# Conditioned four-layer network with gated weights, LoRA and routed experts

A Trainium2 kernel in raw Bass, and a series of changes to it. Each change is traced through the code, then its result is given.

For each of four batches the kernel mixes eight masked weight matrices, applies a LoRA layer, runs one routed gated expert, and then sums shared and top-2 routed experts onto the activations. Every fp32 operand is split into a high and a low float32r part, and TensorE forms three products per pair in PSUM. After a lead-in for batch 0, each pass streams the hidden units of one batch and, except the last, interleaves the preparation of the next. Weight chunks pass through the five `raw` buffers and the split units through the five-slot ring or the resident `shared_h` and `shared_l`, while hidden tiles rotate through four buffers. The sync queue loads weights, ScalarE makes activations and most high parts, the Vector engine makes low parts, the other high parts and products, and counting semaphores order them all.

## The inputs

The reference program's inputs, by name, type and shape:

~~~text
x: float32 [4, 512, 256]
cond_8: float32 [4, 8]
L0_cond_weight: float32 [8, 256, 256]
L0_cond_mask: float32 [256, 256]
L0_cond_bias: float32 [256]
L1_cond_W_base: float32 [256, 256]
L1_cond_b_base: float32 [256]
L1_cond_As: float32 [8, 16, 256]
L1_cond_Bs: float32 [8, 256, 16]
L2_cond_W_up: float32 [8, 512, 256]
L2_cond_b_up: float32 [8, 512]
L2_cond_W_gate: float32 [8, 512, 256]
L2_cond_b_gate: float32 [8, 512]
L2_cond_W_down: float32 [8, 256, 512]
L2_cond_b_down: float32 [8, 256]
L3_cond_skill_gate: float32 [8, 256, 1024]
L3_cond_skill_up: float32 [8, 256, 1024]
L3_cond_skill_down: float32 [8, 1024, 256]
L3_cond_shared_gate: float32 [256, 1024]
L3_cond_shared_up: float32 [256, 1024]
L3_cond_shared_down: float32 [1024, 256]
~~~

## The kernel

This version passes the check below.

~~~python
from contextlib import ExitStack
import concourse.bass as bass
from concourse import mybir
ALU = mybir.AluOpType
ACT = mybir.ActivationFunctionType
AX = mybir.AxisListType
F32 = mybir.dt.float32
F32R = mybir.dt.float32r
U32 = mybir.dt.uint32
P = 128
B, T, D = 4, 512, 256
KD = D // P
G = 8
H2 = 512
H3 = 1024
TOP_K = 2
W_SCALE = 1.0 / 12
LORA_SCALE = 32.0 / 16
RANK = 16
LIN0 = KD * P
DOWN0 = 2 * KD * P
UNIT = DOWN0 + D
CHUNK = 2
U2 = H2 // P
U3 = H3 // P
C2, C3 = U2 // CHUNK, U3 // CHUNK
RAW = 5
RING = 5
LAG = 2
HID = 4
STREAM = (
    [("shared", i) for i in range(U3)] + [("expert", i) for i in range(U3 + U3 // 2)]
    + [("layer2", i) for i in range(U2)] + [("expert", i) for i in range(U3 + U3 // 2, 2 * U3)]
)
LAST_STREAM = [s for s in STREAM if s[0] != "layer2"]
SLOTS = len(STREAM)
STREAMED = U3 + U2 + U3
CHUNKS = STREAMED // CHUNK
assert STREAMED % RING == 0 and CHUNKS % RAW == 0 and SLOTS % HID == 0
OWN_X = 5
AT_COPY_X = 0
AT_LOAD_X = 3
AT_X0 = 5
AT_B, AT_EFF, AT_L0, AT_L1 = 2, 7, 9, 13
W0_AT = {1: range(0, 1), 2: range(1, 3), 3: range(3, 5), 4: range(5, 7), 5: range(7, 9), 6: range(9, G + 3)}
AT_L2_END = STREAM.index(("layer2", U2 - 1)) + LAG + 1
C_A, C_B = 0, D
C_W = C_B + D
C_MASK = C_W + KD * D
C_BIAS0 = C_MASK + KD * D
C_BIAS1 = C_BIAS0 + KD
CONSTS = C_BIAS1 + KD
TAB = G + 1
BIAS2 = 2 * U2 + KD
def build(nc, tab, x, w0, consts, w2, bias2, w3, out):
    with ExitStack() as ctx:
        def sb(name, shape, dt=F32):
            return ctx.enter_context(nc.sbuf_tensor(name, shape, dt))
        def bank(name):
            return ctx.enter_context(nc.psum_tensor(name, [P, T], F32))
        def sem(name):
            return ctx.enter_context(nc.semaphore(name))
        tab_sb = sb("tab_sb", [P, B, TAB])
        cur = sb("cur", [P, TAB])
        ranked = sb("ranked", [P, B, G])
        expert_ids = sb("expert_ids", [P, B * G], U32)
        neg_max = sb("neg_max", [P, B])
        exps = sb("exps", [P, B, G])
        exp_sum = sb("exp_sum", [P, B])
        inv_sum = sb("inv_sum", [P, B])
        top_p = sb("top_p", [P, TOP_K, B])
        top_sum = sb("top_sum", [P, B])
        inv_top = sb("inv_top", [P, B])
        top_w = sb("top_w", [P, TOP_K, B])
        top_ws = sb("top_ws", [P, TOP_K, B])
        mix = sb("mix", [P, B, TOP_K])
        cur_mix = sb("cur_mix", [P, TOP_K])
        const_sb = sb("const_sb", [P, CONSTS])
        w0_raw = sb("w0_raw", [P, G, KD * D])
        w0_sum = sb("w0_sum", [P, KD * D])
        w0_h, w0_l = sb("w0_h", [P, KD, D], F32R), sb("w0_l", [P, KD, D], F32R)
        a_h, a_l = sb("a_h", [P, D], F32R), sb("a_l", [P, D], F32R)
        b_h, b_l = sb("b_h", [P, D], F32R), sb("b_l", [P, D], F32R)
        w1_f = sb("w1_f", [P, KD * D])
        b_f = w1_f[:, 0:D]
        w1_h, w1_l = sb("w1_h", [P, KD, D], F32R), sb("w1_l", [P, KD, D], F32R)
        bias2_sb = sb("bias2_sb", [P, BIAS2])
        x_f = sb("x_f", [P, KD, T])
        xf_h, xf_l = sb("xf_h", [P, 2, KD, T], F32R), sb("xf_l", [P, 2, KD, T], F32R)
        x_3 = sb("x_3", [P, KD, T])
        x3_h, x3_l = sb("x3_h", [P, KD, T], F32R), sb("x3_l", [P, KD, T], F32R)
        out_sb = sb("out_sb", [P, KD, T])
        raw = sb("raw", [P, RAW, CHUNK * UNIT])
        ring_h, ring_l = sb("ring_h", [P, RING, UNIT], F32R), sb("ring_l", [P, RING, UNIT], F32R)
        shared_h, shared_l = sb("shared_h", [P, U3, UNIT], F32R), sb("shared_l", [P, U3, UNIT], F32R)
        act_out = sb("act_out", [P, 2, T])
        hid_f = sb("hid_f", [P, 2, T])
        hid_h, hid_l = sb("hid_h", [P, HID, T], F32R), sb("hid_l", [P, HID, T], F32R)
        act_ps = [bank(f"act_ps{i}") for i in range(2)]
        lin_ps = [bank(f"lin_ps{i}") for i in range(2)]
        aux_ps = [bank(f"aux_ps{i}") for i in range(KD)]
        out_ps = [bank(f"out_ps{i}") for i in range(KD)]
        tab_loaded, const_loaded = sem("tab_loaded"), sem("const_loaded")
        w0_loaded = [sem(f"w0_loaded{i}") for i in range(G // 2)]
        x_moved = sem("x_moved")
        bias2_loaded = sem("bias2_loaded")
        raw_loaded = [sem(f"raw_loaded{i}") for i in range(RAW)]
        gate_step, exp_done, mix_copied = sem("gate_step"), sem("exp_done"), sem("mix_copied")
        a_high, a_split = sem("a_high"), sem("a_split")
        cur_copied, b_scaled, b_high, b_split = sem("cur_copied"), sem("b_scaled"), sem("b_high"), sem("b_split")
        w0_step = sem("w0_step")
        w1_added, w1_high, w1_split = sem("w1_added"), sem("w1_high"), sem("w1_split")
        eff_done, l0_done, l1_done, l2_half = sem("eff_done"), sem("l0_done"), sem("l1_done"), sem("l2_half")
        x_updated, x_high, x_split = sem("x_updated"), sem("x_high"), sem("x_split")
        x3_high, x3_split, x3_copied = sem("x3_high"), sem("x3_split"), sem("x3_copied")
        weight_high, weight_split = sem("weight_high"), sem("weight_split")
        act_ready, lin_ready = sem("act_ready"), sem("lin_ready")
        act_done, hid_done = sem("act_done"), sem("hid_done")
        hid_high, hid_split, down_done = sem("hid_high"), sem("hid_split"), sem("down_done")
        out_half, out_ready = sem("out_half"), sem("out_ready")
        def unit_no(b, slot):
            return b * SLOTS + (U2 + slot)
        def split_no(b, q):
            return b * STREAMED + (U2 + U3 + q)
        def update_no(b, step, k):
            return b * (3 * KD) + ((step - 1) * KD + k)
        def x_no(b, step, k):
            return b * (4 * KD) + (step * KD + k)
        def ring_pos(q):
            return (U2 + q) % RING
        def chunk_raw(first, b, j):
            return (first + j) % RAW, b * (CHUNKS // RAW) + ((first + j) // RAW + 1)
        LEAD = C2 + C3
        def product(pe, ps, w_h, w_l, m_h, m_l, first, last):
            nc.tensor.matmul(ps, w_h, m_h, start=first, stop=False)
            nc.tensor.matmul(ps, w_l, m_h, start=False, stop=False)
            return nc.tensor.matmul(ps, w_h, m_l, start=False, stop=last)
        def products_by_chunk(pe, targets, x_h, x_l, x_first):
            for k in range(KD):
                pe.wait_ge(x_high, x_first + (k + 1))
                for ps, w_h, w_l in targets:
                    nc.tensor.matmul(ps, w_h(k), x_h[:, k, :], start=k == 0, stop=False)
                    nc.tensor.matmul(ps, w_l(k), x_h[:, k, :], start=False, stop=False)
                pe.wait_ge(x_split, x_first + (k + 1))
                lasts = [nc.tensor.matmul(ps, w_h(k), x_l[:, k, :], start=False, stop=k == KD - 1)
                         for ps, w_h, w_l in targets]
            return lasts
        def first_up_products(pe, n, par, w_h, w_l, x_h, x_l, x_first, may_wait):
            if may_wait:
                pe.wait_ge(act_done, n - 1)
                pe.wait_ge(hid_done, n - 1)
            act_last, lin_last = products_by_chunk(pe, [
                (ps[par][:, :], lambda k, c=c: w_h[:, c + k * P:c + k * P + P], lambda k, c=c: w_l[:, c + k * P:c + k * P + P])
                for ps, c in ((act_ps, 0), (lin_ps, LIN0))], x_h, x_l, x_first)
            act_last.then_inc(act_ready, 1)
            lin_last.then_inc(lin_ready, 1)
        def up_products(pe, n, par, w_h, w_l, m_h, m_l, may_wait):
            if may_wait:
                pe.wait_ge(act_done, n - 1)
            for k in range(KD):
                last = product(pe, act_ps[par][:, :], w_h[:, k * P:(k + 1) * P], w_l[:, k * P:(k + 1) * P],
                               m_h[:, k, :], m_l[:, k, :], k == 0, k == KD - 1)
            last.then_inc(act_ready, 1)
            if may_wait:
                pe.wait_ge(hid_done, n - 1)
            for k in range(KD):
                c = LIN0 + k * P
                last = product(pe, lin_ps[par][:, :], w_h[:, c:c + P], w_l[:, c:c + P],
                               m_h[:, k, :], m_l[:, k, :], k == 0, k == KD - 1)
            last.then_inc(lin_ready, 1)
        def down_products(pe, n, buf, w_h, w_l, banks, first, final, half):
            pe.wait_ge(hid_split, n + 1)
            for m in range(KD):
                c = DOWN0 + m * P
                last = product(pe, banks[m][:, :], w_h[:, c:c + P], w_l[:, c:c + P],
                               hid_h[:, buf, :], hid_l[:, buf, :], first, final)
                if final and m == 0:
                    last.then_inc(half, 1)
            last.then_inc(down_done, 1)
        def effective_products(pe, b, ps):
            pe.wait_ge(b_split, b + 1)
            for m in range(KD):
                last = product(pe, ps[:, m * D:(m + 1) * D], a_h[:, m * P:(m + 1) * P], a_l[:, m * P:(m + 1) * P],
                               b_h[:, :], b_l[:, :], True, True)
            last.then_inc(eff_done, 1)
        def layer0_products(pe, b):
            pe.wait_ge(w0_step, W0_STEPS * b + W0_STEPS)
            pe.wait_ge(x_split, x_no(b, 0, KD))
            pe.wait_ge(w1_added, b + 1)
            for m in range(KD):
                for k in range(KD):
                    last = product(pe, aux_ps[m][:, :], w0_h[:, k, m * P:(m + 1) * P], w0_l[:, k, m * P:(m + 1) * P],
                                   xf_h[:, 0, k, :], xf_l[:, 0, k, :], k == 0, k == KD - 1)
                last.then_inc(l0_done, 1)
        def layer1_products(pe, b):
            pe.wait_ge(w1_split, b + 1)
            pe.wait_ge(x_updated, update_no(b, 1, KD))
            lasts = products_by_chunk(pe, [
                (aux_ps[m][:, :], lambda k, m=m: w1_h[:, k, m * P:(m + 1) * P],
                 lambda k, m=m: w1_l[:, k, m * P:(m + 1) * P]) for m in range(KD)],
                xf_h[:, 1], xf_l[:, 1], x_no(b, 1, 0))
            for last in lasts:
                last.then_inc(l1_done, 1)
        def unit_weights(kind, i, q):
            if kind == "shared":
                return shared_h[:, i, :], shared_l[:, i, :]
            return ring_h[:, ring_pos(q), :], ring_l[:, ring_pos(q), :]
        def split_places(first, b, j, u, kind, i, q):
            buf, times = chunk_raw(first, b, j)
            h, l = unit_weights(kind, i, q)
            return raw[:, buf, u * UNIT:(u + 1) * UNIT], h, l, raw_loaded[buf], times
        def split_high(act, no, places, freed):
            src, h, _, loaded, times = places
            act.wait_ge(loaded, 16 * times)
            if freed is not None:
                act.wait_ge(down_done, freed)
            nc.scalar.activation(h, src, ACT.Copy).then_inc(weight_high, 1)
        def split_low(dve, no, places):
            src, h, l, _, _ = places
            dve.wait_ge(weight_high, no + 1)
            nc.vector.tensor_tensor(l, src, h.bitcast(F32), ALU.subtract).then_inc(weight_split, 1)
        def lead_places(no):
            if no < U2:
                return split_places(0, 0, no // CHUNK, no % CHUNK, "layer2", no, no - U2)
            return split_places(0, 0, no // CHUNK, no % CHUNK, "shared", no - U2, 0)
        def ring_job(b, q, streamed):
            slot = streamed[q]
            if q < RING:
                freed = unit_no(b, 0)
            else:
                freed = unit_no(b, streamed[q - RING]) + 1
            return split_no(b, q), split_places(LEAD, b, q // CHUNK, q % CHUNK, "ring", 0, q), freed
        def unit_activation(act, n, par, kind, i, may_wait):
            act.wait_ge(act_ready, n + 1)
            if may_wait:
                act.wait_ge(hid_done, n - 1)
            if kind == "layer2":
                nc.scalar.activation(act_out[:, par, :], act_ps[par][:, :], ACT.Silu,
                                     bias=bias2_sb[:, i:i + 1]).then_inc(act_done, 1)
            else:
                nc.scalar.activation(act_out[:, par, :], act_ps[par][:, :],
                                     ACT.Gelu_apprx_tanh).then_inc(act_done, 1)
        def front_high(act, b, step, lead=False):
            for k in range(KD):
                if step:
                    act.wait_ge(x_updated, update_no(b, step, k) + 1)
                elif lead:
                    act.wait_ge(x_moved, 16)
                elif k == 0:
                    act.wait_ge(x_moved, 16 * (1 + KD) * b + 16 - 16 * KD)
                nc.scalar.activation(xf_h[:, step % 2, k, :], x_f[:, k, :], ACT.Copy).then_inc(x_high, 1)
        def scale_b(act, b):
            act.wait_ge(cur_copied, b + 1)
            nc.scalar.activation(b_f[:, :], const_sb[:, C_B:C_B + D], ACT.Copy, scale=cur[:, G:G + 1])\
                .then_inc(b_scaled, 1)
            act.wait_ge(b_scaled, b + 1)
            nc.scalar.activation(b_h[:, :], b_f[:, :], ACT.Copy).then_inc(b_high, 1)
        def high_w1(act, b):
            act.wait_ge(w1_added, b + 1)
            nc.scalar.activation(w1_h.rearrange("p k o -> p (k o)"), w1_f[:, :], ACT.Copy).then_inc(w1_high, 1)
        def high_x3(act, b):
            nc.scalar.activation(x3_h[:, :, :], x_f[:, :, :], ACT.Copy).then_inc(x3_high, 1)
        def unit_hidden(dve, n, par, buf, kind, i, may_wait):
            dve.wait_ge(act_done, n + 1)
            dve.wait_ge(lin_ready, n + 1)
            if kind == "shared":
                ins = nc.vector.tensor_tensor(hid_f[:, par, :], act_out[:, par, :], lin_ps[par][:, :], ALU.mult)
            elif kind == "expert":
                e = i // U3
                ins = nc.vector.scalar_tensor_tensor(
                    out=hid_f[:, par, :], in0=act_out[:, par, :], scalar=cur_mix[:, e:e + 1],
                    in1=lin_ps[par][:, :], op0=ALU.mult, op1=ALU.mult)
            else:
                ins = nc.vector.scalar_tensor_tensor(
                    out=hid_f[:, par, :], in0=lin_ps[par][:, :], scalar=bias2_sb[:, U2 + i:U2 + i + 1],
                    in1=act_out[:, par, :], op0=ALU.add, op1=ALU.mult)
            ins.then_inc(hid_done, 1)
            dve.wait_ge(hid_done, n + 1)
            if may_wait:
                dve.wait_ge(down_done, n - (HID - 1))
            nc.vector.tensor_copy(hid_h[:, buf, :], hid_f[:, par, :]).then_inc(hid_high, 1)
            dve.wait_ge(hid_high, n + 1)
            nc.vector.tensor_tensor(hid_l[:, buf, :], hid_f[:, par, :], hid_h[:, buf, :].bitcast(F32),
                                    ALU.subtract).then_inc(hid_split, 1)
        def front_low(dve, b, step):
            for k in range(KD):
                dve.wait_ge(x_high, x_no(b, step, k) + 1)
                nc.vector.tensor_tensor(xf_l[:, step % 2, k, :], x_f[:, k, :], xf_h[:, step % 2, k, :].bitcast(F32),
                                        ALU.subtract).then_inc(x_split, 1)
        def add_to_x(m, bias):
            nc.vector.scalar_tensor_tensor(
                out=x_f[:, m, :], in0=aux_ps[m][:, :], scalar=bias[:, m:m + 1], in1=x_f[:, m, :],
                op0=ALU.add, op1=ALU.add).then_inc(x_updated, 1)
        def after_layer0(dve, b):
            for m in range(KD):
                dve.wait_ge(l0_done, KD * b + m + 1)
                add_to_x(m, const_sb[:, C_BIAS0:C_BIAS0 + KD])
        def after_layer1(dve, b):
            for m in range(KD):
                dve.wait_ge(l1_done, KD * b + m + 1)
                add_to_x(m, const_sb[:, C_BIAS1:C_BIAS1 + KD])
        def after_layer2(dve, b, used):
            dve.wait_ge(l2_half, b + 1)
            add_to_x(0, bias2_sb[:, 2 * U2:2 * U2 + KD])
            dve.wait_ge(down_done, used)
            add_to_x(1, bias2_sb[:, 2 * U2:2 * U2 + KD])
        def take_columns(dve, b):
            src = tab_sb[:, b, :] if isinstance(b, int) else tab_sb[:, bass.ds(b, 1), :]
            nc.vector.tensor_copy(cur[:, :], src).then_inc(cur_copied, 1)
        def low_b(dve, b):
            dve.wait_ge(b_high, b + 1)
            nc.vector.tensor_tensor(b_l[:, :], b_f[:, :], b_h[:, :].bitcast(F32), ALU.subtract).then_inc(b_split, 1)
        W0_STEPS = G + 3
        def w0_steps(dve, b, steps):
            for s in steps:
                if s > 0:
                    dve.wait_ge(w0_step, W0_STEPS * b + s)
                if s == 0:
                    ins = nc.vector.tensor_scalar(w0_sum[:, :], w0_raw[:, 0, :], cur[:, 0:1], None, ALU.mult)
                elif s < G:
                    ins = nc.vector.scalar_tensor_tensor(
                        out=w0_sum[:, :], in0=w0_raw[:, s, :], scalar=cur[:, s:s + 1], in1=w0_sum[:, :],
                        op0=ALU.mult, op1=ALU.add)
                elif s == G:
                    ins = nc.vector.tensor_tensor(w0_sum[:, :], w0_sum[:, :],
                                                  const_sb[:, C_MASK:C_MASK + KD * D], ALU.mult)
                elif s == G + 1:
                    ins = nc.vector.tensor_copy(w0_h.rearrange("p k o -> p (k o)"), w0_sum[:, :])
                else:
                    ins = nc.vector.tensor_tensor(w0_l.rearrange("p k o -> p (k o)"), w0_sum[:, :],
                                                  w0_h.rearrange("p k o -> p (k o)").bitcast(F32), ALU.subtract)
                ins.then_inc(w0_step, 1)
        def add_w1(dve, b, ps):
            dve.wait_ge(eff_done, b + 1)
            nc.vector.scalar_tensor_tensor(
                out=w1_f[:, :], in0=ps[:, :], scalar=LORA_SCALE, in1=const_sb[:, C_W:C_W + KD * D],
                op0=ALU.mult, op1=ALU.add).then_inc(w1_added, 1)
        def low_w1(dve, b):
            dve.wait_ge(w1_high, b + 1)
            nc.vector.tensor_tensor(w1_l.rearrange("p k o -> p (k o)"), w1_f[:, :],
                                    w1_h.rearrange("p k o -> p (k o)").bitcast(F32), ALU.subtract)\
                .then_inc(w1_split, 1)
        def low_x3(dve, b):
            dve.wait_ge(x3_high, b + 1)
            nc.vector.tensor_tensor(x3_l[:, :, :], x_f[:, :, :], x3_h[:, :, :].bitcast(F32),
                                    ALU.subtract).then_inc(x3_split, 1)
        def copy_x3(dve):
            nc.vector.tensor_copy(x_3[:, :, :], x_f[:, :, :]).then_inc(x3_copied, 1)
        def finish_batch(dve, b, used):
            for m in range(KD):
                if m == 0:
                    dve.wait_ge(out_half, b + 1)
                else:
                    dve.wait_ge(down_done, used)
                nc.vector.tensor_tensor(out_sb[:, m, :], out_ps[m][:, :], x_3[:, m, :], ALU.add)\
                    .then_inc(out_ready, 1)
        block = ctx.enter_context(nc.Block())
        @block.sync
        def _(sp):
            sp.dma_start(tab_sb[:, :, :], tab).then_inc(tab_loaded, 16)
            for i in range(G // 2):
                sp.dma_start(w0_raw[:, 2 * i:2 * i + 2, :], w0[:, 2 * i:2 * i + 2, :]).then_inc(w0_loaded[i], 16)
                if i == 1:
                    sp.dma_start(const_sb[:, :], consts).then_inc(const_loaded, 16)
            sp.wait_ge(gate_step, 2 * B)
            def load_chunk(first, b, j, src, wait):
                buf, _ = chunk_raw(first, b, j)
                if wait:
                    sp.wait_ge(weight_split, b * STREAMED + CHUNK * (first + j - RAW + 1))
                sp.dma_start(raw[:, buf, :], src).then_inc(raw_loaded[buf], 16)
            def load_layer2(first, b, j0, of):
                e2 = sp.value_load(expert_ids[0:1, bass.ds(of * G, 1)], min_val=0, max_val=G - 1)
                if first:
                    sp.wait_ge(x_updated, update_no(of, 1, 0))
                sp.dma_start(bias2_sb[:, :], bias2[bass.ds(e2, 1), :, :]).then_inc(bias2_loaded, 16)
                for c in range(C2):
                    load_chunk(first, b, j0 + c, w2[bass.ds(e2 * C2 + c, 1), :, :], first > 0)
            load_layer2(0, 0, 0, 0)
            for c in range(C3):
                j = C2 + c
                load_chunk(0, 0, j, w3[G * C3 + c, :, :], j >= RAW)
            L2_AFTER = (1, C3 // 2 - 1)
            def load_pass(b, last):
                j = 0
                for e in range(TOP_K):
                    e3 = sp.value_load(expert_ids[0:1, bass.ds(b * G + e, 1)], min_val=0, max_val=G - 1)
                    for c in range(C3):
                        load_chunk(LEAD, b, j, w3[bass.ds(e3 * C3 + c, 1), :, :], True)
                        j += 1
                        if (e, c) == L2_AFTER and not last:
                            load_layer2(LEAD, b, j, b + 1)
                            j += C2
            with sp.Fori(0, B - 1) as b:
                load_pass(b, False)
            load_pass(B - 1, True)
        @block.tensor
        def _(pe):
            pe.wait_ge(a_split, 1)
            effective_products(pe, 0, out_ps[0])
            layer0_products(pe, 0)
            layer1_products(pe, 0)
            for n in range(U2 + LAG):
                if n < U2:
                    pe.wait_ge(weight_split, n + 1)
                    w = unit_weights("layer2", n, n - U2)
                    if n == 0:
                        first_up_products(pe, n, n % 2, *w, xf_h[:, 0], xf_l[:, 0], x_no(0, 2, 0), False)
                    else:
                        up_products(pe, n, n % 2, *w, xf_h[:, 0], xf_l[:, 0], n >= 2)
                if n >= LAG:
                    d = n - LAG
                    w = unit_weights("layer2", d, d - U2)
                    down_products(pe, d, d % HID, *w, aux_ps, d == 0, d == U2 - 1, l2_half)
            def one_pass(b, stream):
                streamed = [s for s, (kind, _) in enumerate(stream) if kind != "shared"]
                for s in range(len(stream) + LAG):
                    if stream is STREAM:
                        if s == AT_EFF:
                            effective_products(pe, b + 1, aux_ps[0])
                        if s == AT_L0:
                            layer0_products(pe, b + 1)
                        if s == AT_L1:
                            layer1_products(pe, b + 1)
                    if s < len(stream):
                        kind, i = stream[s]
                        q = streamed.index(s) if kind != "shared" else 0
                        w = unit_weights(kind, i, q)
                        if s == OWN_X:
                            pe.wait_ge(x3_split, b + 1)
                        if kind == "layer2" and i == 0:
                            pe.wait_ge(x_split, x_no(b + 1, 2, KD))
                        if kind == "shared":
                            pe.wait_ge(weight_split, U2 + i + 1)
                        else:
                            pe.wait_ge(weight_split, split_no(b, q) + 1)
                        if s == 0:
                            first_up_products(pe, unit_no(b, s), s % 2, *w, xf_h[:, 1], xf_l[:, 1],
                                              x_no(b, 3, 0), True)
                        elif kind == "layer2":
                            up_products(pe, unit_no(b, s), s % 2, *w, xf_h[:, 0], xf_l[:, 0], True)
                        elif s < OWN_X:
                            up_products(pe, unit_no(b, s), s % 2, *w, xf_h[:, 1], xf_l[:, 1], True)
                        else:
                            up_products(pe, unit_no(b, s), s % 2, *w, x3_h, x3_l, True)
                    if s >= LAG:
                        d = s - LAG
                        kind, i = stream[d]
                        q = streamed.index(d) if kind != "shared" else 0
                        w = unit_weights(kind, i, q)
                        if d == 0:
                            pe.wait_ge(x3_copied, b + 1)
                        if kind == "layer2":
                            down_products(pe, unit_no(b, d), (U2 + d) % HID, *w, aux_ps, i == 0, i == U2 - 1, l2_half)
                        else:
                            down_products(pe, unit_no(b, d), (U2 + d) % HID, *w, out_ps, d == 0,
                                          d == len(stream) - 1, out_half)
            with pe.Fori(0, B - 1) as b:
                one_pass(b, STREAM)
            one_pass(B - 1, LAST_STREAM)
        GATE_NEG = 2 * B + 1
        @block.scalar
        def _(act):
            act.dma_start(x_f[:, :, :], x[:, 0, :, :]).then_inc(x_moved, 16)
            act.wait_ge(gate_step, GATE_NEG)
            for b in range(B):
                ins = nc.scalar.activation(exps[:, b, :], ranked[:, b, :], ACT.Exp, bias=neg_max[:, b:b + 1],
                                           accum_out=exp_sum[:, b:b + 1])
            ins.then_inc(exp_done, 1)
            front_high(act, 0, 0, lead=True)
            def lead_high(*nos):
                for no in nos:
                    split_high(act, no, lead_places(no), None)
            act.wait_ge(const_loaded, 16)
            nc.scalar.activation(a_h[:, :], const_sb[:, C_A:C_A + D], ACT.Copy).then_inc(a_high, 1)
            scale_b(act, 0)
            high_w1(act, 0)
            front_high(act, 0, 1)
            lead_high(0, 1)
            front_high(act, 0, 2)
            lead_high(2, 3, 4)
            act.wait_ge(bias2_loaded, 16)
            for n in range(U2):
                unit_activation(act, n, n % 2, "layer2", n, n >= 2)
                lead_high(U2 + 1 + n)
            front_high(act, 0, 3)
            lead_high(*range(2 * U2 + 1, U2 + U3))
            def load_x(b):
                act.wait_ge(x3_copied, b)
                act.wait_ge(x3_split, b)
                act.dma_start(x_f[:, :, :], x[:, bass.ds(b, 1), :, :]).then_inc(x_moved, 16)
            def store(b):
                for m in range(KD):
                    act.wait_ge(out_ready, KD * b + m + 1)
                    dst = out[:, b, m, :] if isinstance(b, int) else out[:, bass.ds(b, 1), m, :]
                    act.dma_start(dst, out_sb[:, m, :]).then_inc(x_moved, 16)
            def one_pass(b, stream):
                streamed = [s for s, (kind, _) in enumerate(stream) if kind != "shared"]
                for s, (kind, i) in enumerate(stream):
                    if kind == "layer2" and i == 0:
                        act.wait_ge(bias2_loaded, 16 * (b + 2))
                    unit_activation(act, unit_no(b, s), s % 2, kind, i, True)
                    if s + 2 in streamed:
                        split_high(act, *ring_job(b, streamed.index(s + 2), streamed))
                    if s == AT_COPY_X:
                        high_x3(act, b)
                    if stream is STREAM:
                        if s == AT_B:
                            scale_b(act, b + 1)
                        if s == AT_LOAD_X:
                            load_x(b + 1)
                        if s == AT_X0:
                            front_high(act, b + 1, 0)
                        if s == AT_EFF + 1:
                            high_w1(act, b + 1)
                        if s == AT_L0 + 1:
                            front_high(act, b + 1, 1)
                        if s == AT_L1 + 1:
                            front_high(act, b + 1, 2)
                        if s == AT_L2_END:
                            front_high(act, b + 1, 3)
            with act.Fori(0, B - 1) as b:
                one_pass(b, STREAM)
                store(b)
            one_pass(B - 1, LAST_STREAM)
            store(B - 1)
            act.wait_ge(x_moved, 16 * (1 + KD) * B)
        @block.vector
        def _(dve):
            step = 0
            def gate(ins):
                nonlocal step
                ins.then_inc(gate_step, 1)
                step += 1
            def weigh_experts():
                nonlocal step
                dve.wait_ge(exp_done, 1)
                gate(nc.vector.reciprocal(inv_sum[:, :], exp_sum[:, :]))
                dve.wait_ge(gate_step, step)
                for k in range(TOP_K):
                    gate(nc.vector.tensor_tensor(top_p[:, k, :], exps[:, :, k], inv_sum[:, :], ALU.mult))
                dve.wait_ge(gate_step, step)
                gate(nc.vector.tensor_tensor(top_sum[:, :], top_p[:, 0, :], top_p[:, 1, :], ALU.add))
                dve.wait_ge(gate_step, step)
                gate(nc.vector.reciprocal(inv_top[:, :], top_sum[:, :]))
                dve.wait_ge(gate_step, step)
                for k in range(TOP_K):
                    gate(nc.vector.tensor_tensor(top_w[:, k, :], top_p[:, k, :], inv_top[:, :], ALU.mult))
                dve.wait_ge(gate_step, step)
                gate(nc.vector.tensor_scalar(top_ws[:, :, :], top_w[:, :, :], W_SCALE, None, ALU.mult))
                dve.wait_ge(gate_step, step)
                for k in range(TOP_K):
                    gate(nc.vector.scalar_tensor_tensor(
                        out=mix[:, :, k], in0=top_w[:, k, :], scalar=1.0 - W_SCALE, in1=top_ws[:, k, :],
                        op0=ALU.mult, op1=ALU.add))
            dve.wait_ge(tab_loaded, 16)
            for b in range(B):
                gate(nc.vector.max(ranked[:, b, :], tab_sb[:, b, 0:G]))
            dve.wait_ge(gate_step, step)
            for b in range(B):
                gate(nc.vector.max_index(expert_ids[:, b * G:(b + 1) * G], ranked[:, b, :], tab_sb[:, b, 0:G]))
            dve.wait_ge(gate_step, step)
            gate(nc.vector.tensor_scalar(neg_max[:, :], ranked[:, :, 0], -1.0, None, ALU.mult))
            assert step == GATE_NEG
            take_columns(dve, 0)
            def lead_low(*nos):
                for no in nos:
                    split_low(dve, no, lead_places(no))
            dve.wait_ge(cur_copied, 1)
            for i in range(G // 2):
                dve.wait_ge(w0_loaded[i], 16)
                w0_steps(dve, 0, range(2 * i, 2 * i + 2))
                if i == 1:
                    front_low(dve, 0, 0)
                    dve.wait_ge(a_high, 1)
                    nc.vector.tensor_tensor(a_l[:, :], const_sb[:, C_A:C_A + D], a_h[:, :].bitcast(F32),
                                            ALU.subtract).then_inc(a_split, 1)
                    low_b(dve, 0)
            w0_steps(dve, 0, range(G, W0_STEPS))
            add_w1(dve, 0, out_ps[0])
            low_w1(dve, 0)
            after_layer0(dve, 0)
            front_low(dve, 0, 1)
            lead_low(0, 1)
            after_layer1(dve, 0)
            front_low(dve, 0, 2)
            lead_low(2, 3, 4)
            dve.wait_ge(bias2_loaded, 16)
            for n in range(U2):
                unit_hidden(dve, n, n % 2, n % HID, "layer2", n, False)
                if n < U2 - 1:
                    lead_low(U2 + 1 + n)
            after_layer2(dve, 0, U2)
            front_low(dve, 0, 3)
            copy_x3(dve)
            lead_low(*range(2 * U2, U2 + U3))
            weigh_experts()
            dve.wait_ge(gate_step, step)
            def one_pass(b, stream):
                streamed = [s for s, (kind, _) in enumerate(stream) if kind != "shared"]
                src = mix[:, b, :] if isinstance(b, int) else mix[:, bass.ds(b, 1), :]
                nc.vector.tensor_copy(cur_mix[:, :], src).then_inc(mix_copied, 1)
                if stream is STREAM:
                    take_columns(dve, b + 1)
                for s, (kind, i) in enumerate(stream):
                    if stream is STREAM:
                        if s == AT_EFF + 1:
                            add_w1(dve, b + 1, aux_ps[0])
                        if s == AT_L0 + 1:
                            after_layer0(dve, b + 1)
                        if s == AT_L1 + 1:
                            after_layer1(dve, b + 1)
                        if s == AT_L2_END:
                            after_layer2(dve, b + 1, unit_no(b, AT_L2_END - LAG))
                    if kind == "layer2" and i == 0:
                        dve.wait_ge(bias2_loaded, 16 * (b + 2))
                    if kind == "expert" and i == 0:
                        dve.wait_ge(mix_copied, b + 1)
                    unit_hidden(dve, unit_no(b, s), s % 2, (U2 + s) % HID, kind, i, True)
                    if s + 2 in streamed:
                        no, places, _ = ring_job(b, streamed.index(s + 2), streamed)
                        split_low(dve, no, places)
                    if s == AT_COPY_X + 1:
                        low_x3(dve, b)
                    if stream is STREAM:
                        if s == 0:
                            dve.wait_ge(cur_copied, b + 2)
                        if s in W0_AT:
                            w0_steps(dve, b + 1, W0_AT[s])
                        if s == AT_B + 1:
                            low_b(dve, b + 1)
                        if s == AT_X0 + 1:
                            front_low(dve, b + 1, 0)
                        if s == AT_EFF + 2:
                            low_w1(dve, b + 1)
                        if s == AT_L0 + 2:
                            front_low(dve, b + 1, 1)
                        if s == AT_L1 + 2:
                            front_low(dve, b + 1, 2)
                        if s == AT_L2_END:
                            front_low(dve, b + 1, 3)
            with dve.Fori(0, B - 1) as b:
                one_pass(b, STREAM)
                finish_batch(dve, b, unit_no(b, SLOTS))
                dve.wait_ge(out_ready, KD * b + KD)
                copy_x3(dve)
            one_pass(B - 1, LAST_STREAM)
            dve.wait_ge(x_moved, 16 * (B + KD * (B - 1)))
            finish_batch(dve, B - 1, unit_no(B - 1, len(LAST_STREAM)))
def kernel(x, cond_8, L0_cond_weight, L0_cond_mask, L0_cond_bias, L1_cond_W_base, L1_cond_b_base, L1_cond_As,
           L1_cond_Bs, L2_cond_W_up, L2_cond_b_up, L2_cond_W_gate, L2_cond_b_gate, L2_cond_W_down, L2_cond_b_down,
           L3_cond_skill_gate, L3_cond_skill_up, L3_cond_skill_down, L3_cond_shared_gate, L3_cond_shared_up,
           L3_cond_shared_down):
    import numpy as np
    import concourse.bacc as bacc
    from concourse.bass_utils import run_bass_kernel_spmd
    def features_first(a):
        a = np.asarray(a)
        a = a.reshape(*a.shape[:-2], a.shape[-2] // P, P, a.shape[-1])
        return np.moveaxis(a, -2, -3)
    def columns(v):
        return features_first(np.asarray(v)[..., None])[..., 0]
    def units(into_act, linear, down):
        e, _, hidden = into_act.shape
        n = hidden // P
        def up(a):
            a = a.reshape(e, KD, P, n, P).transpose(0, 3, 2, 1, 4)
            return a.reshape(e, n, P, KD * P)
        packed = np.concatenate([up(into_act), up(linear), down.reshape(e, n, P, D)], axis=-1)
        packed = packed.reshape(e, n // CHUNK, CHUNK, P, UNIT).transpose(0, 1, 3, 2, 4)
        return packed.reshape(e * n // CHUNK, P, CHUNK * UNIT)
    def swap(a):
        return np.swapaxes(np.asarray(a), -1, -2)
    cond = np.asarray(cond_8)
    tab = np.concatenate([np.broadcast_to(cond[None], (P, B, G)),
                          np.repeat(cond.T, RANK, axis=0)[:, :, None]], axis=-1)
    consts = np.concatenate([
        np.asarray(L1_cond_As).reshape(G * RANK, D),
        np.asarray(L1_cond_Bs).transpose(0, 2, 1).reshape(G * RANK, D),
        features_first(swap(L1_cond_W_base)).reshape(P, KD * D),
        features_first(swap(L0_cond_mask)).reshape(P, KD * D),
        columns(L0_cond_bias), columns(L1_cond_b_base)], axis=1)
    arrays = {
        "tab": tab,
        "x": features_first(swap(x)).transpose(1, 0, 2, 3),
        "w0": features_first(swap(L0_cond_weight)).transpose(1, 0, 2, 3).reshape(P, G, KD * D),
        "consts": consts,
        "w2": units(swap(L2_cond_W_up), swap(L2_cond_W_gate), swap(L2_cond_W_down)),
        "bias2": np.concatenate([columns(L2_cond_b_up), columns(L2_cond_b_gate), columns(L2_cond_b_down)], axis=-1),
        "w3": units(*(np.concatenate([np.asarray(a), np.asarray(s)[None]]) for a, s in (
            (L3_cond_skill_gate, L3_cond_shared_gate), (L3_cond_skill_up, L3_cond_shared_up),
            (L3_cond_skill_down, L3_cond_shared_down)))),
    }
    arrays = {f"{k}_dram": np.ascontiguousarray(v) for k, v in arrays.items()}
    nc = bacc.Bacc("TRN2", target_bir_lowering=False, num_devices=1)
    ins = [nc.dram_tensor(k, v.shape, mybir.dt.from_np(v.dtype), kind="ExternalInput").ap()
           for k, v in arrays.items()]
    out = nc.dram_tensor("out_dram", (P, B, KD, T), F32, kind="ExternalOutput").ap()
    build(nc, *ins, out)
    r = run_bass_kernel_spmd(nc, [arrays], core_ids=[0])
    got = r.results[0]["out_dram"]
    return np.ascontiguousarray(np.asarray(got).transpose(1, 3, 2, 0).reshape(B, T, D))
~~~

## The check

Each version is built for the chip and then run in the instruction-level simulator with its race detector on. The run must end, and the outputs must be finite and agree with the reference within bounds. A version can fail by a data race (a PSUM bank conflict among them), a semaphore race, a deadlock, NaN or inf, wrong values, a read of memory that it has not written, or a refusal by the build. The simulator fills memory that was never written with NaN and refuses most reads of bytes that still belong to an earlier tile.

## Change 1, to the kernel above

This one passes the check and is taken as given; a later change starts from it.

~~~diff
--- before.py
+++ after.py
@@ -282,10 +282,10 @@
             dve.wait_ge(hid_high, n + 1)
             nc.vector.tensor_tensor(hid_l[:, buf, :], hid_f[:, par, :], hid_h[:, buf, :].bitcast(F32),
                                     ALU.subtract).then_inc(hid_split, 1)
-        def front_low(dve, b, step):
+        def front_low(eng, b, step):
             for k in range(KD):
-                dve.wait_ge(x_high, x_no(b, step, k) + 1)
-                nc.vector.tensor_tensor(xf_l[:, step % 2, k, :], x_f[:, k, :], xf_h[:, step % 2, k, :].bitcast(F32),
+                eng.wait_ge(x_high, x_no(b, step, k) + 1)
+                eng.tensor_tensor(xf_l[:, step % 2, k, :], x_f[:, k, :], xf_h[:, step % 2, k, :].bitcast(F32),
                                         ALU.subtract).then_inc(x_split, 1)
         def add_to_x(m, bias):
             nc.vector.scalar_tensor_tensor(
@@ -307,9 +307,9 @@
         def take_columns(dve, b):
             src = tab_sb[:, b, :] if isinstance(b, int) else tab_sb[:, bass.ds(b, 1), :]
             nc.vector.tensor_copy(cur[:, :], src).then_inc(cur_copied, 1)
-        def low_b(dve, b):
-            dve.wait_ge(b_high, b + 1)
-            nc.vector.tensor_tensor(b_l[:, :], b_f[:, :], b_h[:, :].bitcast(F32), ALU.subtract).then_inc(b_split, 1)
+        def low_b(eng, b):
+            eng.wait_ge(b_high, b + 1)
+            eng.tensor_tensor(b_l[:, :], b_f[:, :], b_h[:, :].bitcast(F32), ALU.subtract).then_inc(b_split, 1)
         W0_STEPS = G + 3
         def w0_steps(dve, b, steps):
             for s in steps:
~~~

## Change 2, to the kernel above

~~~diff
--- before.py
+++ after.py
@@ -587,14 +587,11 @@
             dve.wait_ge(bias2_loaded, 16)
             for n in range(U2):
                 unit_hidden(dve, n, n % 2, n % HID, "layer2", n, False)
-                if n < U2 - 1:
-                    lead_low(U2 + 1 + n)
             after_layer2(dve, 0, U2)
             front_low(dve, 0, 3)
             copy_x3(dve)
-            lead_low(*range(2 * U2, U2 + U3))
-            weigh_experts()
             dve.wait_ge(gate_step, step)
+            dve.wait_ge(weight_split, U2 + U3)
             def one_pass(b, stream):
                 streamed = [s for s, (kind, _) in enumerate(stream) if kind != "shared"]
                 src = mix[:, b, :] if isinstance(b, int) else mix[:, bass.ds(b, 1), :]
~~~

The change removes the vector block's later `lead_low` calls and its `weigh_experts` call, and adds a wait on `weight_split` before the passes. Two things are to be checked: whether `mix` is written before `one_pass` copies it into `cur_mix`, and whether the remaining instructions raise `weight_split` to every count that is waited for, `U2 + U3` included.

`mix` is written only by the last loop of `weigh_experts`, and the diff deletes that function's one call. The first instruction of `one_pass`, `nc.vector.tensor_copy(cur_mix[:, :], src)`, would read memory that nothing has written. This second fault stands behind the added wait on the same queue, so the wait is met first. `dve.wait_ge(gate_step, step)` passes, because `step` is 9 and nine gates have counted.

`lead_low(0, 1)` and `lead_low(2, 3, 4)` remain and raise `weight_split` to 5. `dve.wait_ge(weight_split, U2 + U3)` asks for 12. Every other increment comes from `split_low` inside `one_pass`, behind that wait on the Vector queue. The Vector queue therefore waits for itself.

The other queues stop behind it. TensorE runs the first shared unit at count 5 and wants 6 for the second. ScalarE then wants `act_ready` 6, which that second unit would raise. The sync queue wants `weight_split` 6 before its eighth chunk. No queue can raise the count, so the kernel deadlocks.

Verdict: it deadlocks.

Result: the version deadlocked.

~~~text
DeadlockException: Deadlock detected!
simulate(): machine quiescent with 5 timeline(s) still parked — deadlock:
  Core 0: DVE waits for an instruction of its own.
  The program has branches, so an instruction said to be still to come may never run.
  Core 0: DVE is stuck at I-2413 (RegisterMove, just before kernel.py:598): weight_split (Sem137) is 5 and must be >= 12. DVE I-2560 (TensorTensor, kernel.py:221) would add 1, but comes 69 instructions after this wait, on the same engine; 35 more instructions would add to it.
  Core 0: PL is stuck at I-3171 (EventSemaphore): barrier_Pool_Activation_PE_DVE_SP_gather (Sem96) is 0 and must be >= 4. ACT I-3162 (Drain, just after kernel.py:495) would add 1, but comes 240 instructions after I-1891, where ACT is stuck; 3 more instructions would add to it.
[cut]
~~~

## Change 3, on top of change 1

~~~diff
--- before.py
+++ after.py
@@ -100,7 +100,7 @@
         lin_ps = [bank(f"lin_ps{i}") for i in range(2)]
         aux_ps = [bank(f"aux_ps{i}") for i in range(KD)]
         out_ps = [bank(f"out_ps{i}") for i in range(KD)]
-        tab_loaded, const_loaded = sem("tab_loaded"), sem("const_loaded")
+        tab_loaded, l1_loaded, mask_loaded = sem("tab_loaded"), sem("l1_loaded"), sem("mask_loaded")
         w0_loaded = [sem(f"w0_loaded{i}") for i in range(G // 2)]
         x_moved = sem("x_moved")
         bias2_loaded = sem("bias2_loaded")
@@ -183,14 +183,21 @@
                 last = product(pe, ps[:, m * D:(m + 1) * D], a_h[:, m * P:(m + 1) * P], a_l[:, m * P:(m + 1) * P],
                                b_h[:, :], b_l[:, :], True, True)
             last.then_inc(eff_done, 1)
-        def layer0_products(pe, b):
-            pe.wait_ge(w0_step, W0_STEPS * b + W0_STEPS)
+        def layer0_products(pe, b, shares_bank):
             pe.wait_ge(x_split, x_no(b, 0, KD))
-            pe.wait_ge(w1_added, b + 1)
+            if shares_bank:
+                pe.wait_ge(w1_added, b + 1)
+            pe.wait_ge(w0_step, W0_STEPS * b + W0_STEPS - 1)
             for m in range(KD):
+                cols = slice(m * P, (m + 1) * P)
                 for k in range(KD):
-                    last = product(pe, aux_ps[m][:, :], w0_h[:, k, m * P:(m + 1) * P], w0_l[:, k, m * P:(m + 1) * P],
-                                   xf_h[:, 0, k, :], xf_l[:, 0, k, :], k == 0, k == KD - 1)
+                    nc.tensor.matmul(aux_ps[m][:, :], w0_h[:, k, cols], xf_h[:, 0, k, :], start=k == 0, stop=False)
+                    nc.tensor.matmul(aux_ps[m][:, :], w0_h[:, k, cols], xf_l[:, 0, k, :], start=False, stop=False)
+                if m == 0:
+                    pe.wait_ge(w0_step, W0_STEPS * b + W0_STEPS)
+                for k in range(KD):
+                    last = nc.tensor.matmul(aux_ps[m][:, :], w0_l[:, k, cols], xf_h[:, 0, k, :],
+                                            start=False, stop=k == KD - 1)
                 last.then_inc(l0_done, 1)
         def layer1_products(pe, b):
             pe.wait_ge(w1_split, b + 1)
@@ -215,10 +222,10 @@
             if freed is not None:
                 act.wait_ge(down_done, freed)
             nc.scalar.activation(h, src, ACT.Copy).then_inc(weight_high, 1)
-        def split_low(dve, no, places):
+        def split_low(eng, no, places):
             src, h, l, _, _ = places
-            dve.wait_ge(weight_high, no + 1)
-            nc.vector.tensor_tensor(l, src, h.bitcast(F32), ALU.subtract).then_inc(weight_split, 1)
+            eng.wait_ge(weight_high, no + 1)
+            eng.tensor_tensor(l, src, h.bitcast(F32), ALU.subtract).then_inc(weight_split, 1)
         def lead_places(no):
             if no < U2:
                 return split_places(0, 0, no // CHUNK, no % CHUNK, "layer2", no, no - U2)
@@ -361,7 +368,8 @@
             for i in range(G // 2):
                 sp.dma_start(w0_raw[:, 2 * i:2 * i + 2, :], w0[:, 2 * i:2 * i + 2, :]).then_inc(w0_loaded[i], 16)
                 if i == 1:
-                    sp.dma_start(const_sb[:, :], consts).then_inc(const_loaded, 16)
+                    sp.dma_start(const_sb[:, 0:C_MASK], consts[:, 0:C_MASK]).then_inc(l1_loaded, 16)
+            sp.dma_start(const_sb[:, C_MASK:], consts[:, C_MASK:]).then_inc(mask_loaded, 16)
             sp.wait_ge(gate_step, 2 * B)
             def load_chunk(first, b, j, src, wait):
                 buf, _ = chunk_raw(first, b, j)
@@ -397,7 +405,7 @@
         def _(pe):
             pe.wait_ge(a_split, 1)
             effective_products(pe, 0, out_ps[0])
-            layer0_products(pe, 0)
+            layer0_products(pe, 0, False)
             layer1_products(pe, 0)
             for n in range(U2 + LAG):
                 if n < U2:
@@ -418,7 +426,7 @@
                         if s == AT_EFF:
                             effective_products(pe, b + 1, aux_ps[0])
                         if s == AT_L0:
-                            layer0_products(pe, b + 1)
+                            layer0_products(pe, b + 1, True)
                         if s == AT_L1:
                             layer1_products(pe, b + 1)
                     if s < len(stream):
@@ -458,6 +466,15 @@
                 one_pass(b, STREAM)
             one_pass(B - 1, LAST_STREAM)
         GATE_NEG = 2 * B + 1
+        @block.gpsimd
+        def _(pool):
+            front_low(pool, 0, 0)
+            pool.wait_ge(a_high, 1)
+            pool.tensor_tensor(a_l[:, :], const_sb[:, C_A:C_A + D], a_h[:, :].bitcast(F32), ALU.subtract)\
+                .then_inc(a_split, 1)
+            low_b(pool, 0)
+            for no in range(U2 + U3):
+                split_low(pool, no, lead_places(no))
         @block.scalar
         def _(act):
             act.dma_start(x_f[:, :, :], x[:, 0, :, :]).then_inc(x_moved, 16)
@@ -470,7 +487,7 @@
             def lead_high(*nos):
                 for no in nos:
                     split_high(act, no, lead_places(no), None)
-            act.wait_ge(const_loaded, 16)
+            act.wait_ge(l1_loaded, 16)
             nc.scalar.activation(a_h[:, :], const_sb[:, C_A:C_A + D], ACT.Copy).then_inc(a_high, 1)
             scale_b(act, 0)
             high_w1(act, 0)
@@ -569,32 +586,23 @@
             for i in range(G // 2):
                 dve.wait_ge(w0_loaded[i], 16)
                 w0_steps(dve, 0, range(2 * i, 2 * i + 2))
-                if i == 1:
-                    front_low(dve, 0, 0)
-                    dve.wait_ge(a_high, 1)
-                    nc.vector.tensor_tensor(a_l[:, :], const_sb[:, C_A:C_A + D], a_h[:, :].bitcast(F32),
-                                            ALU.subtract).then_inc(a_split, 1)
-                    low_b(dve, 0)
+            dve.wait_ge(mask_loaded, 16)
             w0_steps(dve, 0, range(G, W0_STEPS))
             add_w1(dve, 0, out_ps[0])
             low_w1(dve, 0)
             after_layer0(dve, 0)
             front_low(dve, 0, 1)
-            lead_low(0, 1)
             after_layer1(dve, 0)
             front_low(dve, 0, 2)
-            lead_low(2, 3, 4)
+            weigh_experts()
             dve.wait_ge(bias2_loaded, 16)
             for n in range(U2):
                 unit_hidden(dve, n, n % 2, n % HID, "layer2", n, False)
-                if n < U2 - 1:
-                    lead_low(U2 + 1 + n)
             after_layer2(dve, 0, U2)
             front_low(dve, 0, 3)
             copy_x3(dve)
-            lead_low(*range(2 * U2, U2 + U3))
-            weigh_experts()
             dve.wait_ge(gate_step, step)
+            dve.wait_ge(weight_split, U2 + U3)
             def one_pass(b, stream):
                 streamed = [s for s, (kind, _) in enumerate(stream) if kind != "shared"]
                 src = mix[:, b, :] if isinstance(b, int) else mix[:, bass.ds(b, 1), :]
~~~

The change moves the lead-in low splits of `a`, `b`, the first `x` and the twelve weight units to GpSimd, divides the `consts` load, reorders `layer0_products` and calls `weigh_experts` earlier. Two things are to be checked: whether `x_split` and `weight_split`, now raised by two engines, reach each count only after the data it stands for, and whether the waits in `layer0_products` cover `w0_h`, `w0_l` and `aux_ps` in every batch.

`front_low(pool, 0, 0)` raises `x_split` to 2. The Vector engine's first raise, in `front_low(dve, 0, 1)`, needs `x_high` 3, hence `x_updated`, hence `l0_done`, which TensorE signals behind its own wait for `x_split` 2. On `weight_split`, GpSimd adds 12, and `dve.wait_ge(weight_split, U2 + U3)` holds back the Vector engine's adds. The Trainium skill's GPSIMD page has each core finish its share of one instruction before the next, so counts follow unit order. No GpSimd instruction reads another's output. The last highs follow `front_high(act, 0, 3)`, fed by `after_layer2`, which precedes that Vector wait, so 12 is reached.

Step `G + 1` writes `w0_h` as the tenth of 11 counts, and the first wait asks for `W0_STEPS * b + W0_STEPS - 1`. `w0_l` is the eleventh, awaited at `m == 0` before any `w0_l` product. Batch 0's `effective_products` uses `out_ps[0]`; later batches use `aux_ps[0]`, and `True` keeps their wait on `w1_added`, raised by its reader. Mask and biases are read behind `mask_loaded`.

Verdict: it passes the check.

Result: the version passed the check.

## Change 4, to the kernel above

~~~diff
--- before.py
+++ after.py
@@ -37,12 +37,12 @@
 STREAMED = U3 + U2 + U3
 CHUNKS = STREAMED // CHUNK
 assert STREAMED % RING == 0 and CHUNKS % RAW == 0 and SLOTS % HID == 0
-OWN_X = 5
+OWN_X = 4
 AT_COPY_X = 0
-AT_LOAD_X = 3
-AT_X0 = 5
-AT_B, AT_EFF, AT_L0, AT_L1 = 2, 7, 9, 13
-W0_AT = {1: range(0, 1), 2: range(1, 3), 3: range(3, 5), 4: range(5, 7), 5: range(7, 9), 6: range(9, G + 3)}
+AT_LOAD_X = 2
+AT_X0 = 4
+AT_B, AT_EFF, AT_L0, AT_L1 = 1, 4, 8, 12
+W0_AT = {0: range(0, 3), 1: range(3, 5), 2: range(5, 7), 3: range(7, 9), 4: range(9, G + 3)}
 AT_L2_END = STREAM.index(("layer2", U2 - 1)) + LAG + 1
 C_A, C_B = 0, D
 C_W = C_B + D
~~~

The change moves next-batch preparation to earlier slots of the pass and switches to `x3_h` and `x3_l` one slot sooner. Two things are to be checked: whether `x_f` and `xf_h` are rewritten only after their last readers have finished, and whether `cur_copied`, `b_split`, `w0_step` and `w1_added` can reach the counts awaited at the new slots without a cycle between engines.

`load_x(b + 1)` on ScalarE at slot 2 waits for `x3_copied` and `x3_split` at `b + 1`; `low_x3`, the last reader of `x_f`, raises the latter at Vector slot 1. `front_high(act, b + 1, 0)` at slot 4 needs `x_moved` 48b + 32, exactly b + 2 loads and 2b stores of 16, so the load has landed. It rewrites `xf_h[:, 0]`, last read by layer-2 products before the pass. Slot 4's `act_ready` follows them, since the Trainium skill's TensorE page has matmuls complete in program order. `xf_h[:, 1]`, read through slot 3, is rewritten at slot 9 after `l0_done` from slot 8.

`take_columns` raises `cur_copied` before slot 0, where the Vector engine awaits it ahead of `w0_steps`. `scale_b` at slot 1 feeds `low_b` at slot 2, and TensorE awaits `b_split` at slot 4. Its `eff_done` releases `add_w1` at Vector slot 5, ahead of that slot's unit; `high_w1` follows. `w0_step` completes at slot 4 and the `x_split` raises at slot 5, before TensorE awaits them with `w1_added` at slot 8. Every TensorE wait looks back to an earlier slot. ScalarE and the Vector engine wait for TensorE no later than their own slot, and within a pass ScalarE waits for Vector work of its own slot only where that work stands ahead of the slot's unit, so no circle forms.

Verdict: it passes the check.

Result: the version passed the check.
